# A change to a kernel

A Trainium2 kernel in raw Bass. Each change is traced through the code before it is run; then its result is given, and at the end why.

## The inputs

From the reference program:

~~~python
kernel_name = 'mk_prb_d1_jaxref_r4_5be171'
~~~

The reference program's inputs, by name, type and shape:

~~~text
L0_attn_x: float32 [8, 512, 256]
L0_attn_WQ: float32 [256, 256]
L0_attn_WK: float32 [256, 256]
L0_attn_WV: float32 [256, 256]
L0_attn_WO: float32 [256, 256]
L0_ffn_Wq: float32 [16, 256, 64]
L0_ffn_Wk: float32 [16, 256, 64]
L0_ffn_Wv: float32 [16, 8, 256, 64]
L0_ffn_Wo: float32 [16, 8, 64, 256]
L0_ffn_Wsel_v: float32 [16, 8, 256]
L0_ffn_Wsel_o: float32 [16, 8, 256]
L0_ffn_ln1_g: float32 [256]
L0_ffn_ln1_b: float32 [256]
L0_ffn_ln2_g: float32 [256]
L0_ffn_ln2_b: float32 [256]
L0_ffn_W1: float32 [256, 1024]
L0_ffn_b1: float32 [1024]
L0_ffn_W2: float32 [1024, 256]
L0_ffn_b2: float32 [256]
~~~

## The kernel

This version passes the check below. Parts that the changes do not touch are left out, as marked.

~~~python
from contextlib import ExitStack
import concourse.bass as bass
from concourse import mybir
B, S, D = 8, 512, 256
H = 16
CA = D // H
P, E = 64, 8
F = 1024
NROT = 32
HALF = NROT // 2
EPS = 1e-5
NP = 128
TT = S // NP
KC = D // NP
FC = F // NP
HP = H // 2
NQK = 4 * P
NA = 6 * CA
NPROJ = NQK + NA
EP = E // 2
G2 = 2 * E
STK = 6 * CA
BIG = 1e30
SIG_ONE = 17.4
JOBS = ([("proj", t) for t in range(TT)] + [("gt", "last"), ("pvb", "last"), ("pva", "last")]
        + [("qt", 0), ("kt", 0), ("sq", 0), ("sk", 0), ("g", "last", 0), ("g", "last", 1)]
        + [("v", 0, t) for t in range(TT)] + [("g", "last", 2), ("g", "last", 3), ("v", 1, 0)]
        + [("gt", "this"), ("pvb", "this"), ("pva", "this"), ("g", "this", 0), ("g", "this", 1)]
        + [("v", 1, 1), ("g", "this", 2), ("v", 1, 2), ("g", "this", 3), ("v", 1, 3)])
NJ = len(JOBS)
LATE = [j for j in JOBS if "last" in j]
EARLY = [j for j in JOBS if "last" not in j]
FIRST, INNER, TAIL = range(3)
UNITS = 16
FILL = {0: [("v", 0, 0)], 1: [("v", 0, 1)], 2: [("v", 0, 2)], 3: [("v", 0, 3)],
        4: [("g", "last", 2), ("o", "last", 1)], 5: [("g", "last", 3), ("o", "last", 2)], 6: [("o", "last", 3)],
        7: [("v", 1, 0)], 8: [("attend", "this")], 9: [("g", "this", 0), ("g", "this", 1), ("v", 1, 1)],
        10: [("o", "this", 0)], 11: [("g", "this", 2), ("o", "this", 1)], 12: [("v", 1, 2)],
        13: [("g", "this", 3), ("o", "this", 2)], 14: [("v", 1, 3)], 15: [("o", "this", 3)]}
X_T, X_GATE, X_S1T, X_F1, X_F2, X_WO, NX = 0, 2, 6, 8, 16, 20, 24
XB = 4
PRIME = 6
def unit(u):
    return u // 8, (u % 8) // 2, u % 2 == 1
def place(kind, job):
    if kind == FIRST:
        return EARLY.index(job)
    if kind == TAIL:
        return HP * NJ - len(LATE) + LATE.index(job)
    return JOBS.index(job) - len(LATE)
def o_place(kind, which, e):
    if kind == FIRST:
        return e
    if kind == TAIL:
        return (HP * 2 - 1) * EP + e
    return e - EP if which == "last" else e
def fill(kind, u):
    return [f for f in FILL[u] if kind == INNER or "last" not in f]
def build(nc, x, wqk, wv, wo, wsel, w_out, w1, w2, b1, rows, ident, ident_h, mask, sel, rope, rank, a_scratch, out):
    f32, bf16 = mybir.dt.float32, mybir.dt.bfloat16
    f32r = mybir.dt.float32r
    ALU, ACT, AX = mybir.AluOpType, mybir.ActivationFunctionType, mybir.AxisListType
    x_v = x.rearrange("b (t p) d -> b p t d", p=NP)
    out_v = out.rearrange("b (t p) d -> b p t d", p=NP)
    with ExitStack() as ctx:
        def sb(name, shape, dt=f32):
            return ctx.enter_context(nc.sbuf_tensor(name, shape, dt))
        def sem(name):
            return ctx.enter_context(nc.semaphore(name))
# ... lines 70 to 84 left out
        w2_sb = sb("w2_sb", [NP, FC, D])
        zero_hb = sb("zero_hb", [NP, S], bf16)
        wqk_sb = sb("wqk_sb", [NP, KC, NPROJ])
        wv_sb = sb("wv_sb", [NP, KC, 2 * E * P])
# ... lines 89 to 115 left out
        k_h = sb("k_h", [NP, 2, S], f32r)
        k_l = sb("k_l", [NP, 2, S], f32r)
# ... lines 118 to 141 left out
        bank = [ctx.enter_context(nc.psum_tensor(f"bank{i}", [NP, S], f32)) for i in range(8)]
# ... lines 143 to 168 left out
        va_ready = sem("va_ready")
        stack_ready = sem("stack_ready")
        v_ready = sem("v_ready")
        s_full = sem("s_full")
        bias_ready = sem("bias_ready")
        exp_done = sem("exp_done")
        a_scaled = sem("a_scaled")
        t_full = sem("t_full")
        t_free = [sem("t_free_expert"), sem("t_free_causal")]
        t_high = sem("t_high")
        half_out = sem("half_out")
        wv_split = [sem("wv_split0"), sem("wv_split1")]
        xnT_high = sem("xnT_high")
        xnT_split = sem("xnT_split")
        v_split = sem("v_split")
        gpart_ready = sem("gpart_ready")
        o_done = sem("o_done")
        dve_step = sem("dve_step")
        batch_step = sem("batch_step")
        pool_step = sem("pool_step")
        block = ctx.enter_context(nc.Block())
        @block.sync
        def _(sp):
            for dst, src in ((ident_sb[:], ident), (ident_hb[:], ident_h), (mask_sb[:], mask), (sel_sb[:], sel),
                             (rope_sb[:], rope), (rank_sb[:], rank), (b1_sb[:], b1), (rows_sb[:], rows),
                             (wsel_sb[:], wsel), (w_out_sb[:], w_out), (w1_sb[:], w1), (w2_sb[:], w2)):
                sp.dma_start(dst, src).then_inc(consts_in, 16)
            with sp.Fori(0, B) as b:
# ... lines 197 to 214 left out
            sp.wait_ge(out_stored, B * 16 + PRIME)
        @block.gpsimd
        def _(pool):
            nc.gpsimd.memset(zero_hb[:], 0.0).then_inc(zeroed, 1)
            nc.gpsimd.memset(first_pool[:], 0.0).then_inc(zeroed, 1)
            for i, s in enumerate(wv_split):
                nc.gpsimd.memset(primer[:, i:i + 1], 0.0).then_inc(s, PRIME)
            nc.gpsimd.memset(gT[:], 0.0).then_inc(zeroed, 1)
            with pool.Fori(0, B) as b:
                def w_read(kind, b, p, job):
                    at = place(kind, job)
                    pool.wait_ge(w_free[at % 2], b * (HP * NJ // 2) + p * (NJ // 2) + at // 2 + 1 + PRIME)
                def pair(b, p, kind):
                    it = b * HP + p
                    n = 0
                    STEPS = 8
                    def made(ins):
                        nonlocal n
                        n += 1
                        ins.then_inc(pool_step, 1)
                        pool.wait_ge(pool_step, it * STEPS + n)
                    def split_wv(j):
                        cols = slice(j * E * P, (j + 1) * E * P)
                        pool.wait_ge(wv_in[j], it * 16 + 16)
                        pool.wait_ge(v_ready, it * (2 * TT) + (j - 1) * TT + PRIME)
                        made(nc.gpsimd.tensor_tensor(wv_h[:, :, cols], wv_sb[:, :, cols], zero_hb[:, None, :].to_broadcast([NP, KC, E * P]), ALU.add))
                        nc.gpsimd.tensor_tensor(wv_l[:, :, cols], wv_sb[:, :, cols], wv_h.bitcast(f32)[:, :, cols], ALU.subtract).then_inc(wv_split[j], 1)
                    def split_v(j):
                        pool.wait_ge(v_ready, it * (2 * TT) + TT * j + TT + PRIME)
                        made(nc.gpsimd.tensor_tensor(v_hl[:, :, j, 0:P], v_sb[:, :, j, :], zero_hb[:, 0:TT * P].rearrange("q (t c) -> q t c", t=TT), ALU.add))
                        nc.gpsimd.tensor_tensor(v_hl[:, :, j, P:2 * P], v_sb[:, :, j, :], v_hl.bitcast(f32)[:, :, j, 0:P], ALU.subtract).then_inc(v_split, 1)
                    split_wv(0)
                    for t in (TT - 2, TT - 1):
                        w_read(kind, b, p, ("proj", t))
                    src = raw[:, :, NQK:NQK + 4 * CA].rearrange("q t (g c) -> q g t c", g=4)
                    zeros = zero_hb[:, 0:4 * TT * CA].rearrange("q (g t c) -> q g t c", g=4, t=TT)
                    made(nc.gpsimd.tensor_tensor(part[:, :, :, 0, :], src, zeros, ALU.add))
                    made(nc.gpsimd.tensor_tensor(rest[:, 0], src, part[:, :, :, 0, :], ALU.subtract))
                    made(nc.gpsimd.tensor_tensor(part[:, :, :, 1, :], rest[:, 0], zeros, ALU.add))
                    made(nc.gpsimd.tensor_tensor(part[:, :, :, 2, :], rest[:, 0], part[:, :, :, 1, :], ALU.subtract))
                    pq = part[:, 0:2].rearrange("q g t s c -> q (g t) s c")
                    pk = part[:, 2:4].rearrange("q g t s c -> q (g t) s c")
                    sq = stack[:, 0:2].rearrange("q g t s c -> q (g t) s c")
                    sk = stack[:, 2:4].rearrange("q g t s c -> q (g t) s c")
                    nc.gpsimd.tensor_tensor(sq[:, :, 0:3, :], pq[:, :, 0:1, :].to_broadcast([NP, 2 * TT, 3, CA]),
                                            zero_hb[:, 0:6 * TT * CA].rearrange("q (g s c) -> q g s c", s=3, c=CA), ALU.add).then_inc(stack_ready, 1)
                    nc.gpsimd.tensor_copy(sq[:, :, 3:5, :], pq[:, :, 1:2, :].to_broadcast([NP, 2 * TT, 2, CA])).then_inc(stack_ready, 1)
                    nc.gpsimd.tensor_copy(sq[:, :, 5, :], pq[:, :, 2, :]).then_inc(stack_ready, 1)
                    nc.gpsimd.tensor_copy(sk[:, :, 0:3, :], pk).then_inc(stack_ready, 1)
                    nc.gpsimd.tensor_copy(sk[:, :, 3:5, :], pk[:, :, 0:2, :]).then_inc(stack_ready, 1)
                    nc.gpsimd.tensor_copy(sk[:, :, 5, :], pk[:, :, 0, :]).then_inc(stack_ready, 1)
                    if kind == INNER:
                        w_read(kind, b, p, ("pva", "last"))
                    split_wv(1)
                    nc.gpsimd.tensor_tensor(va[:], raw[:, :, NQK + 4 * CA:], zero_hb[:, 0:TT * 2 * CA].rearrange("q (t c) -> q t c", t=TT), ALU.add).then_inc(va_ready, 1)
                    split_v(0)
                    split_v(1)
                    assert n == STEPS, n
                for k in range(KC):
                    pool.wait_ge(x_free[(X_T + k) % XB], b * (NX // XB) + 1 + PRIME)
                    nc.gpsimd.tensor_tensor(xnT_h[:, k, :], xnT[:, k, :], zero_hb[:], ALU.add).then_inc(xnT_high, 1)
                    pool.wait_ge(xnT_high, b * KC + k + 1)
                    nc.gpsimd.tensor_tensor(xnT_l[:, k, :], xnT[:, k, :], xnT_h.bitcast(f32)[:, k, :], ALU.subtract).then_inc(xnT_split, 1)
                pair(b, 0, FIRST)
                with pool.Fori(1, HP) as p:
                    pair(b, p, INNER)
        @block.tensor
        def _(pe):
            pe.wait_ge(consts_in, 12 * 16)
            pe.wait_ge(zeroed, 3)
            for i, s in enumerate((w_full, o_done, t_full)):
                nc.tensor.matmul(bank[7][:, 16 * i:16 * i + 16], zero_hb[:, 0:NP], zero_hb[:, 0:16], start=True, stop=True).then_inc(s, PRIME)
            def three(out, chunks):
                n = 0
                for lh, ll, rh, rl in chunks:
                    for lhs, rhs in ((lh, rh), (lh, rl), (ll, rh)):
                        n += 1
                        last = nc.tensor.matmul(out, lhs, rhs, start=n == 1, stop=n == 3 * len(chunks))
                return last
            with pe.Fori(0, B) as b:
                def x_bank(n):
                    pe.wait_ge(x_free[n % XB], b * (NX // XB) + n // XB + PRIME)
                    return xbank[n % XB]
                def x_read(n):
                    pe.wait_ge(x_free[n % XB], b * (NX // XB) + n // XB + 1 + PRIME)
                pe.wait_ge(xn_ready, b + 1)
                for k in range(KC):
                    o = x_bank(X_T + k)
# ... lines 303 to 312 left out
                for n in range(X_GATE, X_S1T):
                    x_read(n)
                pe.wait_ge(y_free, b * 2 + PRIME)
                for y in ybank:
                    nc.tensor.matmul(y[:], zero_hb[:, 0:NP], zero_hb[:], start=True, stop=True, skip_group_check=True)
                def pair(b, p, kind):
                    it = b * HP + p
                    last_it = it - 1 if kind == INNER else b * HP + (HP - 1)
                    def w_bank(job):
                        at = place(kind, job)
                        pe.wait_ge(w_free[at % 2], b * (HP * NJ // 2) + p * (NJ // 2) + at // 2 + PRIME)
                        return wbank[at % 2]
                    def w_read(job):
                        at = place(kind, job)
                        pe.wait_ge(w_free[at % 2], b * (HP * NJ // 2) + p * (NJ // 2) + at // 2 + 1 + PRIME)
                    def v_job(j, t):
                        o = w_bank(("v", j, t))
                        if t == 0:
                            pe.wait_ge(wv_split[j], it + 1 + PRIME)
                            pe.wait_ge(xnT_split, b * KC + KC)
                        three(o[:], [(xnT_h[:, k, t * NP:(t + 1) * NP], xnT_l[:, k, t * NP:(t + 1) * NP],
                                      wv_h[:, k, j * E * P:(j + 1) * E * P], wv_l[:, k, j * E * P:(j + 1) * E * P]) for k in range(KC)]).then_inc(w_full, 1)
                    def scores(u):
                        j, qt, causal = unit(u)
                        pe.wait_ge(exp_done, it * UNITS + u - 1 + PRIME)
                        o = sbank[u % 2]
                        qs = slice(qt * NP, (qt + 1) * NP)
                        if causal:
                            nc.tensor.matmul(o[:, 0:(qt + 1) * NP], stackT[:, j, qs], stackT[:, 2 + j, 0:(qt + 1) * NP], start=True, stop=False)
                            mm = nc.tensor.matmul(o[:, qs], ident_hb[:], mask_sb[:], start=False, stop=True)
                        else:
                            nc.tensor.matmul(o[:], q_s[:, j, qs], k_h[:, j, :], start=True, stop=False)
                            mm = nc.tensor.matmul(o[:], q_s[:, j, qs], k_l[:, j, :], start=False, stop=True)
                        mm.then_inc(s_full, 1)
                    def turn(u):
                        j, qt, causal = unit(u)
                        pe.wait_ge(t_free[u % 2], it * (UNITS // 2) + u // 2 + PRIME)
                        if causal:
                            pe.wait_ge(a_scaled, it * 8 + u // 2 + 1)
                        else:
                            pe.wait_ge(exp_done, it * UNITS + u + 1 + PRIME)
                        for c in range(qt + 1 if causal else TT):
                            mm = nc.tensor.transpose(tbank[u % 2][:, c * NP:(c + 1) * NP], probs[:, u % 2, c * NP:(c + 1) * NP], ident_sb[:])
                        mm.then_inc(t_full, 1)
                    def attend(which):
                        j, of = (0, it) if which == "this" else (1, last_it)
                        o = w_bank(("gt", which))
                        pe.wait_ge(gpart_ready, of * 2 + j + 1)
                        for t in range(TT):
                            mm = nc.tensor.transpose(o.bitcast(bf16)[0:3 * E, t * NP:(t + 1) * NP], gpart[:, j, t].rearrange("q s e -> q (s e)"), ident_hb[:])
                        mm.then_inc(w_full, 1)
                        o = w_bank(("pvb", which))
                        pe.wait_ge(v_split, of * 2 + j + 1)
                        pe.wait_ge(t_free[0], of * (UNITS // 2) + 4 * j + 4 + PRIME)
                        for k in range(TT):
                            nc.tensor.matmul(o[:], v_hl[:, k, j, :], ptb_h[:, k, :], start=k == 0, stop=False)
                            mm = nc.tensor.matmul(o[:], v_hl[:, k, j, :], ptb_l[:, k, :], start=False, stop=k == TT - 1)
                        mm.then_inc(w_full, 1)
                        o = w_bank(("pva", which))
                        pe.wait_ge(va_ready, of + 1)
                        pe.wait_ge(t_free[1], of * (UNITS // 2) + 4 * j + 4 + PRIME)
                        for k in range(TT):
                            mm = nc.tensor.matmul(o[0:CA, k * NP:S], va[:, k, j * CA:(j + 1) * CA], pta[:, k, k * NP:S], start=k == 0, stop=k == TT - 1)
                        mm.then_inc(w_full, 1)
                    def spread(which, e):
                        if e == 0:
                            w_read(("gt", which))
                        o = w_bank(("g", which, e))
                        nc.tensor.matmul(o[:], sel_sb[:, e, :], gT[:], start=True, stop=True).then_inc(w_full, 1)
                    def project(which, e):
                        j, of = (0, it) if which == "this" else (1, last_it)
                        w_read(("g", which, e))
                        if e == 0:
                            pe.wait_ge(wo_in[j], of * 16 + 16)
                        for t in range(TT):
                            mm = nc.tensor.matmul(ybank[t // 2][:, (t % 2) * D:(t % 2 + 1) * D], u_sb[:, e % 2, t * NP:(t + 1) * NP], wo_sb[:, j * EP + e, :], start=False, stop=False, skip_group_check=True)
                        mm.then_inc(o_done, 1)
                    if kind == TAIL:
                        attend("last")
                        spread("last", 0)
                        for e in range(EP):
                            if e + 1 < EP:
                                spread("last", e + 1)
                            project("last", e)
                        return
                    pe.wait_ge(wqk_in, it * 16 + 16)
                    for t in range(TT):
                        o = w_bank(("proj", t))
                        for k in range(KC):
                            mm = nc.tensor.matmul(o[:, 0:NPROJ], xnT[:, k, t * NP:(t + 1) * NP], wqk_sb[:, k, :], start=k == 0, stop=k == KC - 1)
                        mm.then_inc(w_full, 1)
                    if kind == INNER:
                        attend("last")
                    pe.wait_ge(rope_ready, it + 1 + PRIME)
                    for i, name in enumerate(("qt", "kt")):
                        o = w_bank((name, 0))
                        for t in range(TT):
                            mm = nc.tensor.transpose(o[:, t * NP:(t + 1) * NP], raw[:, t, i * 2 * P:(i + 1) * 2 * P], ident_sb[:])
                        mm.then_inc(w_full, 1)
                    pe.wait_ge(stack_ready, it * 6 + 6)
                    for i, name in enumerate(("sq", "sk")):
                        o = w_bank((name, 0))
                        for g in range(2):
                            for t in range(TT):
                                mm = nc.tensor.transpose(o.bitcast(bf16)[0:STK, (g * TT + t) * NP:(g * TT + t + 1) * NP],
                                                         stack[:, 2 * i + g, t].rearrange("q s c -> q (s c)"), ident_hb[:])
                        mm.then_inc(w_full, 1)
                    if kind == INNER:
                        spread("last", 0)
                        spread("last", 1)
                        project("last", 0)
                    w_read(("sq", 0))
                    w_read(("sk", 0))
                    scores(0)
                    for u in range(UNITS):
                        if u + 1 < UNITS:
                            scores(u + 1)
                        for what, which, *e in fill(kind, u):
                            if what == "v":
                                v_job(which, *e)
                            elif what == "attend":
                                attend(which)
                            elif what == "g":
                                spread(which, *e)
                            else:
                                project(which, *e)
                        turn(u)
                pair(b, 0, FIRST)
                with pe.Fori(1, HP) as p:
                    pair(b, p, INNER)
                pair(b, 0, TAIL)
                pe.wait_ge(exp_done, b * (HP * UNITS) + HP * UNITS + PRIME)
                for free in t_free:
                    pe.wait_ge(free, b * (HP * UNITS // 2) + HP * UNITS // 2 + PRIME)
                pe.wait_ge(s1_ready, b + 1)
                for k in range(KC):
                    o = x_bank(X_S1T + k)
# ... lines 450 to 461 left out
                for t in range(TT):
# ... lines 463 to 465 left out
                    mm.then_inc(x_full, 1)
                pe.wait_ge(a_in, b * 16 + 16)
                for t in range(TT):
                    o = x_bank(X_WO + t)
# ... lines 470 to 473 left out
        def _(act):
# ... lines 475 to 477 left out
            with act.Fori(0, B) as b:
                def roots(i):
                    act.wait_ge(var_ready, b * 3 + i + 1)
                    nc.scalar.activation(root[:], var[:], ACT.Sqrt).then_inc(root_ready, 1)
# ... lines 482 to 491 left out
                def pair(b, p, kind):
                    it = b * HP + p
                    last_it = it - 1 if kind == INNER else b * HP + (HP - 1)
                    def drain(job, *copies, done=None):
                        at = place(kind, job)
                        act.wait_ge(w_full, b * (HP * NJ) + p * NJ + at + 1 + PRIME)
                        for dst, src in copies:
                            last = nc.scalar.activation(dst, src(wbank[at % 2]), ACT.Copy)
                        last.then_inc(w_free[at % 2] if done is None else done, 1)
                    def exps(u):
                        j, qt, causal = unit(u)
                        w = (qt + 1) * NP if causal else S
                        act.wait_ge(bias_ready, it * UNITS + u + 1)
                        act.wait_ge(t_full, it * UNITS + u - 1 + PRIME)
                        nc.scalar.activation(probs[:, u % 2, 0:w], sbank[u % 2][:, 0:w], ACT.Exp, bias=bias[:, u:u + 1],
                                             scale=CA ** -0.5 if causal else P ** -0.5,
                                             accum_out=den[:, j, int(causal), qt:qt + 1]).then_inc(exp_done, 1)
                    def turned(u):
                        j, qt, causal = unit(u)
                        act.wait_ge(t_full, it * UNITS + u + 1 + PRIME)
                        n = qt + 1 if causal else TT
                        dst = pta if causal else ptb_h
                        nc.scalar.activation(dst[:, 0:n, qt * NP:(qt + 1) * NP], tbank[u % 2][:, 0:n * NP].rearrange("q (c m) -> q c m", m=NP),
                                             ACT.Copy).then_inc(t_free[1] if causal else t_high, 1)
                    def attend(which):
                        j = 0 if which == "this" else 1
                        drain(("gt", which), (gT[0:3 * E, :], lambda o: o.bitcast(bf16)[0:3 * E, 0:S]))
                        drain(("pvb", which), (o_low[:], lambda o: o[P:NP, :]), done=half_out)
                        of = it if which == "this" else last_it
                        act.wait_ge(a_stored[j], of * 16 + PRIME)
                        drain(("pva", which), (a_st[:, j, :], lambda o: o[0:CA, :]))
                        at = place(kind, ("pva", which))
                        act.wait_ge(w_free[at % 2], b * (HP * NJ // 2) + p * (NJ // 2) + at // 2 + 1 + PRIME)
                        row = p * (2 * CA) if which == "this" else (HP * 2 - 1) * CA if kind == TAIL else p * (2 * CA) - CA
                        rows = a_scratch[row:row + CA, :] if isinstance(row, int) else a_scratch[bass.ds(row, CA), :]
                        act.dma_start(rows, a_st[:, j, :]).then_inc(a_stored[j], 16)
                    if kind == TAIL:
                        attend("last")
                        return
                    for t in range(TT):
                        drain(("proj", t), (raw[:, t, :], lambda o: o[:, 0:NPROJ]))
                    if kind == INNER:
                        attend("last")
                    drain(("qt", 0), (q_s[0:P, 0, :], lambda o: o[0:P, :]), (q_s[0:P, 1, :], lambda o: o[P:NP, :]), done=half_out)
                    drain(("kt", 0), *((k_h[h * P:(h + 1) * P, j, :], lambda o, j=j: o[j * P:(j + 1) * P, :]) for h in range(2) for j in range(2)), done=half_out)
                    for i, name in enumerate(("sq", "sk")):
                        drain((name, 0), (stackT[:, 2 * i:2 * i + 2, :], lambda o: o.bitcast(bf16)[0:STK, :].rearrange("q (g s) -> q g s", g=2)))
                    exps(0)
                    for u in range(UNITS):
                        if u + 1 < UNITS:
                            exps(u + 1)
                        if u == 8:
                            attend("this")
                        turned(u)
                act.wait_ge(batch_done, b + PRIME)
                pair(b, 0, FIRST)
                with act.Fori(1, HP) as p:
                    pair(b, p, INNER)
                pair(b, 0, TAIL)
                roots(1)
                for k in range(KC):
                    act.wait_ge(x_full, b * NX + X_S1T + k + 1)
                    nc.scalar.activation(s1T[:, k, :], xbank[(X_S1T + k) % XB][:], ACT.Copy).then_inc(x_free[(X_S1T + k) % XB], 1)
                for f in range(FC):
                    act.wait_ge(x_full, b * NX + X_F1 + f + 1)
                    nc.scalar.activation(hT[:, f, :], xbank[(X_F1 + f) % XB][:], ACT.Relu, bias=b1_sb[:, f:f + 1]).then_inc(x_free[(X_F1 + f) % XB], 1)
                roots(2)
        @block.vector
        def _(dve):
            BSTEPS, PSTEPS = 41, 36
# ... lines 562 to 565 left out
            with dve.Fori(0, B) as b:
                nb = 0
                def made(ins):
                    nonlocal nb
                    nb += 1
                    ins.then_inc(batch_step, 1)
                    dve.wait_ge(batch_step, b * BSTEPS + nb)
                def normalize(dst, src, i):
# ... lines 574 to 579 left out
                    made(last)
                    nc.vector.tensor_scalar(var[:], mv[:, :, 1], EPS, None, ALU.add).then_inc(var_ready, 1)
                    dve.wait_ge(root_ready, b * 3 + i + 1)
                    made(nc.vector.reciprocal(rstd[:], root[:]))
                    made(nc.vector.tensor_tensor(root[:], var[:], rstd[:], ALU.mult))
                    made(nc.vector.tensor_tensor(root[:], root[:], rstd[:], ALU.mult))
                    made(nc.vector.tensor_scalar(root[:], root[:], -0.5, 1.5, ALU.mult, ALU.add))
                    made(nc.vector.tensor_tensor(rstd[:], rstd[:], root[:], ALU.mult))
                    for t in range(TT):
                        last = nc.vector.tensor_scalar(dst[:, t, :], src[:, t, :], mv[:, t, 0:1], rstd[:, t:t + 1], ALU.subtract, ALU.mult)
                    return last
                def row(i):
                    return rows_sb[:, i:i + 1, :].to_broadcast([NP, TT, D])
                dve.wait_ge(x_in, b * 16 + 16)
                normalize(xn, x_sb, 0).then_inc(xn_ready, 1)
# ... lines 595 to 616 left out
                def pair(b, p, kind):
                    it = b * HP + p
                    n_p = 0
                    def step(ins):
                        nonlocal n_p
                        n_p += 1
                        ins.then_inc(dve_step, 1)
                        dve.wait_ge(dve_step, it * PSTEPS + n_p)
                    def w_filled(job):
                        at = place(kind, job)
                        dve.wait_ge(w_full, b * (HP * NJ) + p * NJ + at + 1 + PRIME)
                        return wbank[at % 2], w_free[at % 2]
                    def w_read(job):
                        at = place(kind, job)
                        dve.wait_ge(w_free[at % 2], b * (HP * NJ // 2) + p * (NJ // 2) + at // 2 + 1 + PRIME)
                    def v_gate(j, t):
                        o, free = w_filled(("v", j, t))
                        g = gates[:, t, 0, j * E:(j + 1) * E].unsqueeze(2).to_broadcast([NP, E, P])
                        nc.vector.tensor_tensor(vm[:, t % 2, :].rearrange("q (e c) -> q e c", e=E), o[:].rearrange("q (e c) -> q e c", e=E), g, ALU.mult).then_inc(free, 1)
                        w_read(("v", j, t))
                        nc.vector.tensor_reduce(v_sb[:, t, j, :], vm[:, t % 2, :].rearrange("q (e c) -> q c e", e=E), AX.X, ALU.add).then_inc(v_ready, 1)
                    def low_half(n):
                        dve.wait_ge(half_out, b * (HP * 4) + p * 4 + n + 1)
                    def o_sum(which):
                        o, free = w_filled(("pvb", which))
                        low_half(2 if which == "this" else -1 if kind == INNER else HP * 4 - 1)
                        nc.vector.tensor_tensor(oT[0:P, :], o[0:P, :], o_low[:], ALU.add)
                        nc.vector.tensor_tensor(oT[P:NP, :], o[0:P, :], o_low[:], ALU.add).then_inc(free, 1)
                    def t_low(u):
                        qs = slice((u // 2) % TT * NP, ((u // 2) % TT + 1) * NP)
                        dve.wait_ge(t_high, it * (UNITS // 2) + u // 2 + 1)
                        nc.vector.tensor_tensor(ptb_l[:, :, qs], tbank[0][:].rearrange("q (c m) -> q c m", m=NP), ptb_h.bitcast(f32)[:, :, qs], ALU.subtract).then_inc(t_free[0], 1)
                    def row_peak(u):
                        j, qt, causal = unit(u)
                        dve.wait_ge(s_full, it * UNITS + u + 1)
                        step(nc.vector.tensor_reduce(peak[:, u:u + 1], sbank[u % 2][:, 0:(qt + 1) * NP if causal else S], AX.X, ALU.max))
                        nc.vector.tensor_scalar(bias[:, u:u + 1], peak[:, u:u + 1], -(CA ** -0.5 if causal else P ** -0.5), None, ALU.mult).then_inc(bias_ready, 1)
                    def scale_probs(u):
                        j, qt, causal = unit(u)
                        w = (qt + 1) * NP
                        dve.wait_ge(exp_done, it * UNITS + u + 1 + PRIME)
                        step(nc.vector.reciprocal(rden[:, j, 1, qt:qt + 1], den[:, j, 1, qt:qt + 1]))
                        nc.vector.tensor_scalar(probs[:, u % 2, 0:w], probs[:, u % 2, 0:w], rden[:, j, 1, qt:qt + 1], None, ALU.mult).then_inc(a_scaled, 1)
                    def gate_parts(j):
                        dve.wait_ge(exp_done, it * UNITS + 8 * j + 7 + PRIME)
                        step(nc.vector.reciprocal(rden[:, j, 0, :], den[:, j, 0, :]))
                        step(nc.vector.tensor_tensor(gs[:, j, 0], gates[:, :, 1, j * E:(j + 1) * E], rden[:, j, 0, :].unsqueeze(2).to_broadcast([NP, TT, E]), ALU.mult))
                        step(nc.vector.tensor_copy(gpart[:, j, :, 0, :], gs[:, j, 0]))
                        step(nc.vector.tensor_tensor(gs[:, j, 1], gs[:, j, 0], gpart[:, j, :, 0, :], ALU.subtract))
                        step(nc.vector.tensor_copy(gpart[:, j, :, 1, :], gs[:, j, 1]))
                        nc.vector.tensor_tensor(gpart[:, j, :, 2, :], gs[:, j, 1], gpart[:, j, :, 1, :], ALU.subtract).then_inc(gpart_ready, 1)
                    def u_gate(which, e):
                        if e == 0:
                            w_read(("pvb", which))
                        o, free = w_filled(("g", which, e))
                        dve.wait_ge(o_done, b * (HP * 2 * EP) + p * (2 * EP) + o_place(kind, which, e) - 1 + PRIME)
                        nc.vector.tensor_tensor(u_sb[:, e % 2, :], o[:], oT[:], ALU.mult).then_inc(free, 1)
# ... lines 674 to 679 left out
                    for t in (TT - 2, TT - 1):
                        w_read(("proj", t))
                    head = raw[:, :, 0:NQK].rearrange("q t (g c) -> q t g c", g=4)
                    a, c = head[:, :, :, 0:HALF], head[:, :, :, HALF:NROT]
                    cos = rope_sb[:, 0].unsqueeze(2).to_broadcast([NP, TT, 4, HALF])
                    sin = rope_sb[:, 1].unsqueeze(2).to_broadcast([NP, TT, 4, HALF])
                    nc.vector.tensor_tensor(rot[:, 0], a, cos, ALU.mult)
                    nc.vector.tensor_tensor(rot[:, 1], c, sin, ALU.mult)
                    nc.vector.tensor_tensor(rot[:, 2], a, sin, ALU.mult)
                    step(nc.vector.tensor_tensor(rot[:, 3], c, cos, ALU.mult))
                    nc.vector.tensor_tensor(a, rot[:, 0], rot[:, 1], ALU.subtract)
                    nc.vector.tensor_tensor(c, rot[:, 2], rot[:, 3], ALU.add).then_inc(rope_ready, 1)
                    if kind == INNER:
                        o_sum("last")
                    o, free = w_filled(("qt", 0))
                    low_half(0)
                    for j in range(2):
                        last = nc.vector.tensor_tensor(q_s[P:NP, j, :], o[j * P:(j + 1) * P, :], q_s.bitcast(f32)[0:P, j, :], ALU.subtract)
                    last.then_inc(free, 1)
                    o, free = w_filled(("kt", 0))
                    low_half(1)
                    for h in range(2):
                        for j in range(2):
                            last = nc.vector.tensor_tensor(k_l[h * P:(h + 1) * P, j, :], o[j * P:(j + 1) * P, :], k_h.bitcast(f32)[0:P, j, :], ALU.subtract)
                    last.then_inc(free, 1)
                    if kind == INNER:
                        u_gate("last", 0)
                        u_gate("last", 1)
                    row_peak(0)
                    for u in range(UNITS):
                        if u + 1 < UNITS:
                            row_peak(u + 1)
                        if unit(u)[2]:
                            scale_probs(u)
                        for what, which, *e in fill(kind, u):
                            if what == "attend":
                                o_sum(which)
                            elif what == "v":
                                v_gate(which, *e)
                            elif what == "g":
                                u_gate(which, *e)
                        if not unit(u)[2]:
                            t_low(u)
                        if u % 8 == 7:
                            gate_parts(u // 8)
                    assert n_p == PSTEPS, n_p
                pair(b, 0, FIRST)
                with dve.Fori(1, HP) as p:
                    pair(b, p, INNER)
                pair(b, 0, TAIL)
                dve.wait_ge(o_done, b * (HP * 2 * EP) + HP * 2 * EP + PRIME)
                for i, y in enumerate(ybank):
                    nc.vector.tensor_tensor(s1[:, 2 * i:2 * i + 2, :], y[:].rearrange("q (t d) -> q t d", t=2), xn[:, 2 * i:2 * i + 2, :], ALU.add).then_inc(y_free, 1)
                dve.wait_ge(y_free, b * 2 + 2 + PRIME)
                made(normalize(s1, s1, 1))
                made(nc.vector.tensor_tensor(s1[:], s1[:], row(0), ALU.mult))
                nc.vector.tensor_tensor(s1[:], s1[:], row(1), ALU.add).then_inc(s1_ready, 1)
                dve.wait_ge(s1_ready, b + 1)
                for t in range(TT):
                    dve.wait_ge(x_full, b * NX + X_F2 + t + 1)
                    nc.vector.tensor_tensor(acc[:, t, :], xbank[(X_F2 + t) % XB][:, 0:D], s1[:, t, :], ALU.add).then_inc(x_free[(X_F2 + t) % XB], 1)
                for t in range(TT):
                    dve.wait_ge(x_full, b * NX + X_WO + t + 1)
                    nc.vector.tensor_tensor(x_sb[:, t, :], xbank[(X_WO + t) % XB][:, 0:D], x_sb[:, t, :], ALU.add).then_inc(x_free[(X_WO + t) % XB], 1)
                for i in range(XB):
                    dve.wait_ge(x_free[i], b * (NX // XB) + NX // XB + PRIME)
                made(nc.vector.tensor_tensor(acc[:], acc[:], row(4), ALU.add))
                made(normalize(acc, acc, 2))
                made(nc.vector.tensor_tensor(acc[:], acc[:], row(2), ALU.mult))
                made(nc.vector.tensor_tensor(acc[:], acc[:], row(3), ALU.add))
                nc.vector.tensor_tensor(fin[:], acc[:], x_sb[:], ALU.add).then_inc(batch_done, 1)
                assert nb == BSTEPS, nb
def kernel(**inputs):
# ... lines 753 to 758 left out
    def chunks(w):
        return np.ascontiguousarray(w.reshape(-1, NP, w.shape[1]).transpose(1, 0, 2))
# ... lines 761 to 772 left out
    inv = np.float32(10000.0) ** (-np.arange(HALF, dtype=np.float32) / np.float32(HALF))
    ang = np.arange(S, dtype=np.float32)[:, None] * inv[None, :]
    rope = np.stack([np.cos(ang), np.sin(ang)]).astype(np.float32).reshape(2, TT, NP, HALF).transpose(2, 0, 1, 3)
    bf = ml_dtypes.bfloat16
# ... lines 777 to 790 left out
    args = [nc.dram_tensor("in_" + k, v.shape, mb.dt.from_np(v.dtype), kind="ExternalInput").ap() for k, v in arrays.items()]
    scratch = nc.dram_tensor("a_scratch", (D, S), mb.dt.float32, kind="Internal").ap()
    out = nc.dram_tensor("out", (B, S, D), mb.dt.float32, kind="ExternalOutput").ap()
# ... lines 794 to 797 left out
~~~

## The check

Each version is built for the chip and then run in the instruction-level simulator with its race detector on. The run must end, and the outputs must be finite and agree with the reference within bounds. A version can fail by a data race, a semaphore race, a deadlock, NaN or inf, wrong values, a read of memory that it has not written, or a refusal by the build. The simulator fills memory that was never written with NaN and refuses most reads of bytes that still belong to an earlier tile.

## Change 1, to the kernel above

~~~diff
--- before.py
+++ after.py
@@ -34,8 +34,8 @@
 UNITS = 16
 FILL = {0: [("v", 0, 0)], 1: [("v", 0, 1)], 2: [("v", 0, 2)], 3: [("v", 0, 3)],
         4: [("g", "last", 2), ("o", "last", 1)], 5: [("g", "last", 3), ("o", "last", 2)], 6: [("o", "last", 3)],
-        7: [("v", 1, 0)], 8: [("attend", "this")], 9: [("g", "this", 0), ("g", "this", 1), ("v", 1, 1)],
-        10: [("o", "this", 0)], 11: [("g", "this", 2), ("o", "this", 1)], 12: [("v", 1, 2)],
+        7: [("v", 1, 0)], 8: [("attend", "this")], 9: [("causal", "this"), ("g", "this", 0), ("g", "this", 1)],
+        10: [("v", 1, 1), ("o", "this", 0)], 11: [("g", "this", 2), ("o", "this", 1)], 12: [("v", 1, 2)],
         13: [("g", "this", 3), ("o", "this", 2)], 14: [("v", 1, 3)], 15: [("o", "this", 3)]}
 X_T, X_GATE, X_S1T, X_F1, X_F2, X_WO, NX = 0, 2, 6, 8, 16, 20, 24
 XB = 4
@@ -181,6 +181,7 @@
         xnT_high = sem("xnT_high")
         xnT_split = sem("xnT_split")
         v_split = sem("v_split")
+        k_split = sem("k_split")
         gpart_ready = sem("gpart_ready")
         o_done = sem("o_done")
         dve_step = sem("dve_step")
@@ -265,6 +266,8 @@
                     nc.gpsimd.tensor_copy(sk[:, :, 5, :], pk[:, :, 0, :]).then_inc(stack_ready, 1)
                     if kind == INNER:
                         w_read(kind, b, p, ("pva", "last"))
+                    w_read(kind, b, p, ("kt", 0))
+                    nc.gpsimd.tensor_tensor(k_l[P:NP], k_l.bitcast(f32)[0:P], zero_hb[0:P, None, :].to_broadcast([P, 2, S]), ALU.add).then_inc(k_split, 1)
                     split_wv(1)
                     nc.gpsimd.tensor_tensor(va[:], raw[:, :, NQK + 4 * CA:], zero_hb[:, 0:TT * 2 * CA].rearrange("q (t c) -> q t c", t=TT), ALU.add).then_inc(va_ready, 1)
                     split_v(0)
@@ -368,6 +371,8 @@
                             nc.tensor.matmul(o[:], v_hl[:, k, j, :], ptb_h[:, k, :], start=k == 0, stop=False)
                             mm = nc.tensor.matmul(o[:], v_hl[:, k, j, :], ptb_l[:, k, :], start=False, stop=k == TT - 1)
                         mm.then_inc(w_full, 1)
+                    def attend_causal(which):
+                        j, of = (0, it) if which == "this" else (1, last_it)
                         o = w_bank(("pva", which))
                         pe.wait_ge(va_ready, of + 1)
                         pe.wait_ge(t_free[1], of * (UNITS // 2) + 4 * j + 4 + PRIME)
@@ -389,6 +394,7 @@
                         mm.then_inc(o_done, 1)
                     if kind == TAIL:
                         attend("last")
+                        attend_causal("last")
                         spread("last", 0)
                         for e in range(EP):
                             if e + 1 < EP:
@@ -403,6 +409,7 @@
                         mm.then_inc(w_full, 1)
                     if kind == INNER:
                         attend("last")
+                        attend_causal("last")
                     pe.wait_ge(rope_ready, it + 1 + PRIME)
                     for i, name in enumerate(("qt", "kt")):
                         o = w_bank((name, 0))
@@ -421,6 +428,7 @@
                         spread("last", 0)
                         spread("last", 1)
                         project("last", 0)
+                    pe.wait_ge(k_split, it + 1)
                     w_read(("sq", 0))
                     w_read(("sk", 0))
                     scores(0)
@@ -432,6 +440,8 @@
                                 v_job(which, *e)
                             elif what == "attend":
                                 attend(which)
+                            elif what == "causal":
+                                attend_causal(which)
                             elif what == "g":
                                 spread(which, *e)
                             else:
@@ -514,9 +524,10 @@
                         nc.scalar.activation(dst[:, 0:n, qt * NP:(qt + 1) * NP], tbank[u % 2][:, 0:n * NP].rearrange("q (c m) -> q c m", m=NP),
                                              ACT.Copy).then_inc(t_free[1] if causal else t_high, 1)
                     def attend(which):
-                        j = 0 if which == "this" else 1
                         drain(("gt", which), (gT[0:3 * E, :], lambda o: o.bitcast(bf16)[0:3 * E, 0:S]))
                         drain(("pvb", which), (o_low[:], lambda o: o[P:NP, :]), done=half_out)
+                    def attend_causal(which):
+                        j = 0 if which == "this" else 1
                         of = it if which == "this" else last_it
                         act.wait_ge(a_stored[j], of * 16 + PRIME)
                         drain(("pva", which), (a_st[:, j, :], lambda o: o[0:CA, :]))
@@ -527,11 +538,13 @@
                         act.dma_start(rows, a_st[:, j, :]).then_inc(a_stored[j], 16)
                     if kind == TAIL:
                         attend("last")
+                        attend_causal("last")
                         return
                     for t in range(TT):
                         drain(("proj", t), (raw[:, t, :], lambda o: o[:, 0:NPROJ]))
                     if kind == INNER:
                         attend("last")
+                        attend_causal("last")
                     drain(("qt", 0), (q_s[0:P, 0, :], lambda o: o[0:P, :]), (q_s[0:P, 1, :], lambda o: o[P:NP, :]), done=half_out)
                     drain(("kt", 0), *((k_h[h * P:(h + 1) * P, j, :], lambda o, j=j: o[j * P:(j + 1) * P, :]) for h in range(2) for j in range(2)), done=half_out)
                     for i, name in enumerate(("sq", "sk")):
@@ -542,6 +555,8 @@
                             exps(u + 1)
                         if u == 8:
                             attend("this")
+                        if u == 9:
+                            attend_causal("this")
                         turned(u)
                 act.wait_ge(batch_done, b + PRIME)
                 pair(b, 0, FIRST)
@@ -698,9 +713,8 @@
                     last.then_inc(free, 1)
                     o, free = w_filled(("kt", 0))
                     low_half(1)
-                    for h in range(2):
-                        for j in range(2):
-                            last = nc.vector.tensor_tensor(k_l[h * P:(h + 1) * P, j, :], o[j * P:(j + 1) * P, :], k_h.bitcast(f32)[0:P, j, :], ALU.subtract)
+                    for j in range(2):
+                        last = nc.vector.tensor_tensor(k_l[0:P, j, :], o[j * P:(j + 1) * P, :], k_h.bitcast(f32)[0:P, j, :], ALU.subtract)
                     last.then_inc(free, 1)
                     if kind == INNER:
                         u_gate("last", 0)
@@ -711,6 +725,7 @@
                             row_peak(u + 1)
                         if unit(u)[2]:
                             scale_probs(u)
+                            t_low(u - 1)
                         for what, which, *e in fill(kind, u):
                             if what == "attend":
                                 o_sum(which)
@@ -718,8 +733,6 @@
                                 v_gate(which, *e)
                             elif what == "g":
                                 u_gate(which, *e)
-                        if not unit(u)[2]:
-                            t_low(u)
                         if u % 8 == 7:
                             gate_parts(u // 8)
                     assert n_p == PSTEPS, n_p
~~~

### Trace

1. Hunks in order.
- `FILL`: unit 9 becomes `causal, g0, g1`; `("v", 1, 1)` moves to unit 10. Touches `wbank`, `w_full`, `w_free`.
- New semaphore `k_split`, unprimed.
- Pool: waits for the `kt` bank release, copies `k_l[0:P]` to `k_l[P:NP]`, increments `k_split`.
- PE: the `pva` job becomes `attend_causal`, called in TAIL, INNER and the fill loop; `pe.wait_ge(k_split, it + 1)` before `scores(0)`.
- ACT: the same split; `attend_causal("this")` at `u == 9`; touches `a_st`, `a_stored`, `a_scratch`.
- DVE: writes only `k_l[0:P]`; `t_low(u - 1)` moves into the causal unit after `scale_probs(u)`; touches `tbank[0]`, `ptb_l`, `t_high`, `t_free[0]`.

2. Job order on PE against `JOBS`. Units 7 to 14 now issue v10, gt, pvb, pva, g0, g1, v11, g2, v12, g3, v13. `JOBS` lists `gt, pvb, pva, g0, g1, v11, g2, v12, g3, v13` after v10, so `place` still matches. DVE's fill loop has no branch for `"causal"` and skips it. `n_p` stays 16 + 8 + 10 + 1 plus one step in lines left out, since `t_low` has no `step`. Pool's new instruction is not wrapped in `made`, so `n == STEPS` holds.

3. `k_split` counts. Pool runs `pair` for FIRST and INNER, one increment each; PE waits after the TAIL return. Trip `it = 0` waits 1, `it = 9` waits 10, `it = 63` waits 64. Can a second increment land before the wait? Pool's next increment follows `w_read(("kt", 0))` of the next pair, which needs PE's next `kt` transposes, issued after this wait. Each wait is met by one increment.

4. Read of `k_l[0:P]` by Pool. `NJ` = 4+3+6+4+3+5+5 = 30. FIRST: `EARLY.index(("kt",0))` = 5, so the wait is `w_free[1] >= b*120 + 3 + PRIME`; for `b = 0` that is 9, reached by proj1, proj3, then kt. ACT's `kt` drain has `done=half_out`, so the third increment is DVE's `last.then_inc(free, 1)` on the `k_l` subtract. INNER: `JOBS.index` = 8, `len(LATE)` = 7, `at` = 1, wait `p*15 + 1 + PRIME`; `p = 7` gives 112 plus `b*120`. The `j = 0` write precedes `last` on the DVE queue, which the Trainium skill (PSUM — Partial Sum Buffer) calls strict FIFO. Both halves are written before the copy reads them.

5. Overwrite of `k_l[P:NP]` against the previous pair's scores. The last reader is `scores(14)`; this pair's `kt` transposes come later on PE, matmuls complete in program order, and `w_full` of `kt` leads to DVE's release and then Pool's wait. The write comes after that read. This pair's `scores(0)` is held by `k_split`. DVE's next write of `k_l[0:P]` needs the next `kt` job, which PE issues after its `k_split` wait, so Pool's read has ended.

6. Legality of the copy. Both inputs, `k_l.bitcast(f32)[0:P]` and `zero_hb[0:P]`, start at partition 0 with shape [64, 2, 512]; no operand is in PSUM; `zero_hb` was set by Pool's first memset, ordered by the `zeroed` wait on PE upstream of `kt`. The output starts at partition 64. The Trainium skill (GPSIMD Engine Reference) says each Q7 core works on its own 16 partitions for `tensor_tensor`, and it does not say what an output offset of 64 against the inputs does. Every other printed Pool `tensor_tensor` and `tensor_copy` covers all 128 partitions unshifted. This stays open as a possible refusal or misplacement. Adding zero to an already rounded f32r value keeps it.

7. Does the new Pool wait deadlock? `kt` needs `rope_ready` (DVE), bank releases and `half_out`; none needs Pool work after this point. `stack_ready` is incremented before the wait. `split_wv(1)`, `va` and `split_v` are needed from unit 7 on. Neighbours: the copy before touches `sk`, `split_wv(1)` after touches `wv_h`; neither shares bytes. No cycle forms.

8. `t_low` moved. DVE at odd `u`: `row_peak(u+1)`, `scale_probs(u)`, `t_low(u-1)`, fills. Counts are unchanged: `u = 1` waits `t_high >= 1`, `u = 15` waits `it*8 + 8`. `t_low(0)` needs `turned(0)`, which on ACT follows `exps(1)`, and `turn(0)`. Before it DVE needs `s_full` for unit 2; PE issues `scores(2)` after `turn(0)`, waiting `exp_done >= 0 + PRIME` plus... precisely `u - 1 = 1`, met by `exps(0)`. PE's `turn(2)` waits `t_free[0] >= 1 + PRIME`; DVE gets there without anything after `scores(2)`. `v_gate(0,1)` follows; PE needs that release at job v(0,3), unit 3. No wait loops back.

9. Units 7 to 10 by hand. PE unit 8: `scores(9)`, `attend`. The gt job needs `gpart_ready`, given at DVE's end of unit 7; pvb needs `t_free[0] >= it*8 + 4 + PRIME`, the `t_low(6)` now in DVE unit 7, after `row_peak(8)` (`scores(8)` issued at PE unit 7) and `scale_probs(7)`. `v_gate(1,0)` follows and releases the bank that pvb takes. DVE unit 8: `o_sum` needs `half_out` from ACT's `attend("this")` after `exps(9)`, whose `bias_ready` DVE gave just before. PE unit 9: `scores(10)`, then pva takes gt's bank, released by ACT's drain; g0 takes pvb's bank (`o_sum`); g1 takes pva's bank, released by ACT's `attend_causal`, which follows `exps(10)`. `exps(10)` needs `row_peak(10)` and `t_full >= it*16 + 9 + PRIME`, which is `turn(8)`, issued already. DVE unit 9: `scale_probs(9)`, `t_low(8)` (ACT's `turned(8)` is before `exps(10)`), `u_gate` 0 and 1. PE unit 10: v11 takes g0's bank, released by `u_gate(this, 0)`; `turn(10)` waits on `t_low(8)`. All waits resolve.

10. Does moving pva later expose `pta`? `pta` is rewritten by `turned(9)`, which waits `t_full` for `turn(9)`. PE issues `turn(9)` after the unit 9 fills, so the pva matmuls complete first; on ACT `turned(9)` also follows the pva drain. `va` is rewritten by Pool in the next pair, after `w_read(("proj", t))` of that pair, later than pva on PE.

11. `ptb_h`, `ptb_l`, `tbank[0]`. `t_low(8)` overwrites columns 0:128 of `ptb_l`, read by pvb; it waits `t_high` from `turned(8)`, which follows ACT's pvb drain. `t_low(14)` sits in unit 15, before the next pair's pvb "last" wait `of*8 + 8 + PRIME` and before the batch-end wait on `t_free`. DVE reads `tbank[0]` after ACT's read (`t_high`) and before `turn(u+2)` writes (`t_free[0]`), so no two engines meet in that bank.

12. `a_st[:, 0]`: `act.wait_ge(a_stored[j], of * 16 + PRIME)` moved with the drain, and `j` is defined in `attend_causal`. The sync engine's waits and DVE's TAIL block are left out; neither is changed.

13. Weighing. No deadlock, count mismatch or unordered access was found in steps 2 to 12. The one open point is the partition-shifted Pool instruction of step 6, whose treatment by the build is not settled by the printed lines. The riskiest new access is Pool's read of `k_l[0:P]` and write of `k_l[P:NP]`, closed by `w_read(kind, b, p, ("kt", 0))` and `pe.wait_ge(k_split, it + 1)`. The forecast is a pass, with a refusal of that instruction as the main alternative.

Verdict before the run: it passes the check (chance of passing: 66 in 100).

### Result

The version failed with a data race.

~~~text
RaceCondition: Serialization hazard (Pool instruction with Q7 core 4 writing SBUF partitions 64-79 then Pool instruction with Q7 core 0 writing SBUF partitions 64-79): the earlier instruction is Pool instruction #26 and engine Pool is only synchronized with Pool instructions through #20 when the current instruction issues; two Q7 cores both reading, or both writing, the same 16 SBUF partitions at the same time can corrupt data and hang the Pool engine (seen on trn2 hardware). Make the Pool engine wait for the earlier instruction's completion before it issues the current one.
Earlier instruction:
I-213 :  PL TensorCopy out=[dt.bfloat16@stack_set+848:[[1536, 128], [96, 8], [1, 16]]] in=[dt.bfloat16@part_set+384:[[768, 128], [48, 8], [1, 16]]]  update:S[stack_ready]++1
Current instruction:
I-217 :  PL TensorTensor wait:S[w_free1]>=R[Pool_tmp_214] out=[dt.float32r@k_l_set+65536:[[1024, 64], [1, 1024]]] in=[dt.float32@k_l_set:[[1024, 64], [1, 1024]], dt.bfloat16@zero_hb_set:[[512, 64], [0, 2], [1, 512]]] op=AluOpType.add  update:S[k_split]++1
~~~

## Trying a fix

The earlier instruction, #26, is the sixth stack copy, `tensor_copy(sk[:, :, 5, :], ...)`: all 128 partitions, so core 4 writes 64-79. The current one is the new `k_l[P:NP]` copy. Cores count from the operand's start partition, so its core 0 also writes 64-79. Its only wait is `w_free1`. The last `made` proved Pool complete through #20, six instructions earlier; the six copies only increment `stack_ready`. The change's shifted copy set this off. Pool must see `stack_ready >= it * 6 + 6` before it. The same slip stands behind it: `split_wv(1)` writes `wv_h` on 64-79 by core 4 without waiting for core 0, so Pool must also wait for `k_split >= it + 1`. Waits keep the copy on Pool; returning it to DVE would undo it.

~~~diff
--- before.py
+++ after.py
@@ -268,5 +268,7 @@
                         w_read(kind, b, p, ("pva", "last"))
                     w_read(kind, b, p, ("kt", 0))
+                    pool.wait_ge(stack_ready, it * 6 + 6)
                     nc.gpsimd.tensor_tensor(k_l[P:NP], k_l.bitcast(f32)[0:P], zero_hb[0:P, None, :].to_broadcast([P, 2, S]), ALU.add).then_inc(k_split, 1)
+                    pool.wait_ge(k_split, it + 1)
                     split_wv(1)
                     nc.gpsimd.tensor_tensor(va[:], raw[:, :, NQK + 4 * CA:], zero_hb[:, 0:TT * 2 * CA].rearrange("q (t c) -> q t c", t=TT), ALU.add).then_inc(va_ready, 1)
~~~

The two waits separate the shifted copy from the unshifted writes on both sides. Each counts increments that Pool has already issued: six per pair on `stack_ready`, one on `k_split`, with both sems unprimed. Neither can deadlock or meet a later increment early. `STEPS` stays 8. The remaining risk is a second fault hidden so far, in the moved `t_low` or `attend_causal`; the recounted orders of both moves hold. Chance of passing: 87 in 100.

The patched version passed the check.

The run confirms that the two waits together clear the check; the patched version was not run on a chip. The reported pair is cured by the `stack_ready` wait. The `k_split` wait, which no run tested alone, keeps `split_wv(1)` off the shifted copy. Given up is Pool's overlap between neighbouring instructions at these two points. The change stays whole, and the printed lines show no further shifted Pool instruction to mend.

## Why change 1 failed

The deciding rule comes from the message: two cores must not both write, or both read, one 16-partition group at once, whatever the bytes. The Trainium skill (GPSIMD Engine Reference) says that consecutive Pool instructions are no barrier between cores. In the passing kernel the stack copies had only unshifted neighbours, so each group stayed with one core. DVE's release of the `kt` bank does not follow the copies, because PE waits on `stack_ready` only after the `kt` transposes.

The trace in hindsight. Step 7 closed the deciding pair wrongly: "Neighbours: the copy before touches `sk`, `split_wv(1)` after touches `wv_h`; neither shares bytes." It assumed that disjoint bytes make Pool neighbours safe.

Step 6 had seen the shift ("The output starts at partition 64") but followed it only to "a possible refusal or misplacement". The patched version keeps the shifted operands and passes, so neither was the fault. The step cited the GPSIMD page without applying that page's warning that a core starts the next instruction while other cores may still be busy.

Step 13 then found no unordered access and named `w_read` and PE's `k_split` wait as the closing lines, though neither makes Pool wait for its own stack copies.

Step 8 also slipped: `scores(2)` waits `exp_done >= it * 16 + 1 + PRIME`, met by `exps(0)`. The first figure, "0 + PRIME", was wrong, and the step's own correction stands.

To carry over. When a change adds a Pool compute instruction with an operand that starts on other partitions than those of its Pool neighbours, count the Q7 cores from each operand's start partition. Where two such instructions would have different cores writing, or different cores reading, one group of 16 partitions, check that Pool waits for the earlier one's completion before it issues the later one. Disjoint tensors do not order the Q7 cores.
